# A change to a kernel

A Trainium2 kernel in Tile. Each change is traced through the code before it is run; then its result is given, and at the end why.

## The inputs

The reference program's inputs, by name, type and shape:

~~~text
L0_attn_x: float32 [8, 512, 256]
L0_attn_w_gate: float32 [256, 4]
L0_attn_w_q: float32 [256, 128]
L0_attn_w_k: float32 [4, 256, 128]
L0_attn_w_v: float32 [4, 256, 256]
L0_attn_w_gk1: float32 [4, 256, 16]
L0_attn_w_gk2: float32 [4, 16, 128]
L0_attn_b_gk: float32 [4, 128]
L0_attn_w_ks: float32 [256, 128]
L0_attn_w_vs: float32 [256, 256]
L0_attn_w_gk1s: float32 [256, 16]
L0_attn_w_gk2s: float32 [16, 128]
L0_attn_b_gks: float32 [128]
L0_attn_w_g: float32 [256, 256]
L0_attn_w_o: float32 [256, 256]
L0_attn_norm_w: float32 [64]
L0_ffn_Ws: float32 [256, 8]
L0_ffn_bs: float32 [8]
L0_ffn_W1: float32 [8, 256, 1024]
L0_ffn_b1: float32 [8, 1024]
L0_ffn_W2: float32 [8, 1024, 256]
L0_ffn_b2: float32 [8, 256]
~~~

## The kernel

This version passes the check below. Parts that the changes do not touch are left out, as marked.

~~~python
from contextlib import ExitStack
import concourse.bass as bass
import concourse.tile as tile
from concourse import mybir
from concourse._compat import with_exitstack
F32 = mybir.dt.float32
I32 = mybir.dt.int32
AF = mybir.ActivationFunctionType
ALU = mybir.AluOpType
AX = mybir.AxisListType
P = 128
B, S, D = 8, 512, 256
NC = S // P
# ... lines 14 to 16 left out
H, HK, HV = 4, 32, 64
DK, DV = H * HK, H * HV
# ... lines 19 to 26 left out
CH = 64
# ... lines 28 to 34 left out
E, F = 8, 1024
# ... lines 36 to 38 left out
ROW = D + E
# ... lines 40 to 143 left out
):
# ... lines 145 to 151 left out
        psum["mm"] = way_ctx.enter_context(tc.tile_pool(name=f"mm{way}", bufs=n_mm, space=PSUM))
        psum["acc"] = way_ctx.enter_context(tc.tile_pool(name=f"acc{way}", bufs=2, space=PSUM))
    def bank(name):
        return psum["mm"].tile([P, 512], F32, tag="mm", name=name)
    def aux(name):
        return psum["mm"].tile([P, 512], F32, tag="aux", bufs=2, name=name)
# ... lines 158 to 160 left out
        return psum["mm"].tile([P, 2, 512], F32, tag="pair", bufs=1, name=name)
# ... lines 162 to 169 left out
    ident, ones = C("ident"), C("ones")
# ... lines 171 to 247 left out
    def gate_and_logits(bp, sp, up, b, xnT):
        gate = bp.tile([P, NC, DV], F32, tag="gate", name=f"gate_{b}")
# ... lines 250 to 263 left out
            ls = up.tile([P, NC // 2 * DV], F32, tag="sq", name=f"ls_{b}_{i}")
# ... lines 265 to 319 left out
    def head_norms(sp, up, b, halves):
        ms = sp.tile([P, NC, H], F32, tag="ms", name=f"ms_{b}")
        for i in range(NC // 2):
            sq = up.tile([P, 2, DV], F32, tag="sq", name=f"sq_{b}_{i}")
# ... lines 324 to 331 left out
    def projected_out(up, b, xt, halves, gate, ri):
        for i in range(NC // 2):
            og = up.tile([P, 2, DV], F32, tag="og", name=f"og_{b}_{i}")
# ... lines 335 to 362 left out
    def expert_inputs(bp, sp, b, xt):
        xr = bp.tile([P, NC, ROW], F32, tag="xn", name=f"xr_{b}")
        layernorm(sp, xt, xr, f"f{b}")
        xrT = bp.tile([P, 2, S], F32, tag="xrT", bufs=1, name=f"xrT_{b}")
        transposed(xrT, xr, f"f{b}")
        rp = aux(f"rp_{b}")
# ... lines 369 to 377 left out
        re = sp.tile([P, NC, E], F32, tag="re", name=f"re_{b}")
# ... lines 379 to 384 left out
        rm = sp.tile([P, NC], F32, tag="rm", name=f"rm_{b}")
# ... lines 386 to 394 left out
    def finish(bp, sp, up, b, xt, halves, gate):
        ri = head_norms(sp, up, b, halves)
        projected_out(up, b, xt, halves, gate, ri)
        expert_inputs(bp, sp, b, xt)
    NG = 1 + M // 2
    far = cpool.tile([P, B * NG * NCH], F32, name="far")
    squares = cpool.tile([P, 2 * NS + 1], F32, name="squares")
    def attention_by_chunks():
        with ExitStack() as actx:
            wc = actx.enter_context(tc.tile_pool(name="wc", bufs=1))
            bp = actx.enter_context(tc.tile_pool(name="bp", bufs=2))
            sp = actx.enter_context(tc.tile_pool(name="sp", bufs=2))
            up = actx.enter_context(tc.tile_pool(name="up", bufs=2))
            xp = actx.enter_context(tc.tile_pool(name="xp", bufs=4))
            state = [{} for _ in range(B)]
# ... lines 410 to 413 left out
            at = wc.tile([P, NCH // 2, H, CH], F32, name="at")
# ... lines 415 to 429 left out
            def low_rank(m):
                tp = bank(f"w1t_{m}")
                for k in range(2):
                    nc.tensor.transpose(tp[:LOW, k * P : (k + 1) * P], wgk1[:, k, m, :], ident)
# ... lines 434 to 449 left out
            def turned(dst, src, name, pair=True):
                n = src.shape[1]
                both = two_banks(f"tp_{name}") if pair else None
                for k in range(2):
                    tp = both[:, k, :] if pair else aux(f"tp_{name}_{k}")
                    for c in range(n):
                        nc.tensor.transpose(tp[:, c * P : (c + 1) * P], src[:, c, k * P : (k + 1) * P], ident)
                    if not pair:
                        nc.scalar.copy(dst[:, k, :], tp[:, : n * P])
                if pair:
                    nc.scalar.copy(dst, both[:, :, : n * P])
            def a_moments(b):
                state[b]["of_a"] = moments(sp, state[b]["x"], f"a{b}")
            def a_rows(b):
                q = state[b]
                q["xn"] = bp.tile([P, NC, D], F32, tag="xn", name=f"xn_{b}")
                normalised(q["x"], q["xn"], *q["of_a"])
                q["xrows"] = dpool.tile([1 + S, D], F32, name=f"xrows_{b}")
                nc.sync.dma_start(out=q["xrows"][0:1, :], in_=zero)
                nc.sync.dma_start(out=q["xrows"][1:, :].rearrange("(c p) d -> p c d", p=P), in_=q["xn"])
                q["yrows"] = dpool.tile([1 + M * CAP, DV], F32, name=f"yrows_{b}")
                nc.sync.dma_start(out=q["yrows"][0:1, :], in_=zero)
            def a_turned(b, pair=True):
                q = state[b]
                q["xT"] = bp.tile([P, 2, S], F32, tag="xT", bufs=4, name=f"xnT_{b}")
                turned(q["xT"], q["xn"], f"a{b}", pair)
            def gate_products(b):
                q = state[b]
                q["gate"] = bp.tile([P, NC, DV + M], F32, tag="gate", bufs=3, name=f"gate_{b}")
                for c in range(NC):
                    gp = aux(f"gp_{b}_{c}")
                    for k in range(2):
                        nc.tensor.matmul(
                            gp[:, : DV + M],
# ... lines 484 to 488 left out
                    nc.scalar.copy(q["gate"][:, c, :], gp[:, : DV + M])
            def silu_log(b, i):
                q = state[b]
                ls = q["ls", i] = up.tile([P, NC // 2, DV], F32, tag="sq", name=f"ls_{b}_{i}")
                nc.scalar.activation(ls, q["gate"][:, 2 * i : 2 * i + 2, :DV], AF.Abs)
                nc.scalar.activation(ls, ls, AF.Exp, scale=-1.0)
                nc.scalar.activation(ls, ls, AF.Ln, bias=1.0)
            def silu_sum(b, i):
                q = state[b]
                ls = q["ls", i]
                nc.vector.scalar_tensor_tensor(ls, q["gate"][:, 2 * i : 2 * i + 2, :DV], 0.0, ls, ALU.min, ALU.subtract)
            def silu_exp(b, i):
                nc.scalar.activation(state[b]["ls", i], state[b]["ls", i], AF.Exp)
            def silu(b, i):
                q = state[b]
                gf = q["gate"][:, 2 * i : 2 * i + 2, :DV]
                nc.vector.tensor_tensor(gf, gf, q["ls", i], ALU.mult)
            def chosen(b):
                q = state[b]
                lg_in = q["gate"][:, :, DV:]
                mx = sp.tile([P, NC], F32, tag="mx", name=f"mx_{b}")
                nc.vector.tensor_reduce(mx, lg_in, AX.X, ALU.max)
# ... lines 511 to 527 left out
                nc.vector.tensor_reduce(sel, ahead, AX.X, ALU.add)
# ... lines 529 to 533 left out
            def counted(b):
                q = state[b]
# ... lines 536 to 544 left out
            def placed(b):
                q = state[b]
# ... lines 547 to 572 left out
            def who_product(b):
                q = state[b]
                who = q["who"] = aux(f"whoc_{b}")
# ... lines 576 to 583 left out
            def own_rows(b):
                q = state[b]
# ... lines 586 to 594 left out
            def spread_product(b):
                q = state[b]
                q["spread"] = aux(f"sprdc_{b}")
# ... lines 598 to 604 left out
            def kept_rows(b):
                q = state[b]
# ... lines 607 to 614 left out
                nc.vector.tensor_reduce(q["src_f"], pick, AX.X, ALU.add)
            def kept_tokens(b, *pairs):
                q = state[b]
                for n in pairs:
                    if n % 2 == 0:
                        q["xc", n // 2] = bp.tile([P, NC, D], F32, tag="xc", name=f"xc_{b}_{n // 2}")
                    src = bp.tile([P, 2], I32, tag="src", bufs=4, name=f"src_{b}_{n}")
# ... lines 622 to 624 left out
            def output_places(b):
                q = state[b]
# ... lines 627 to 630 left out
                nc.vector.tensor_reduce(tot, rw, AX.X, ALU.add)
# ... lines 632 to 640 left out
                nc.vector.tensor_reduce(two[:, 0, :], at_row, AX.X, ALU.max)
                nc.vector.tensor_reduce(two[:, 1, :], at_row, AX.X, ALU.add)
                nc.vector.tensor_tensor(two[:, 1, :], two[:, 1, :], two[:, 0, :], ALU.subtract)
                q["two"] = two
                wts = q["wts"] = bp.tile([P, 2, NC], F32, tag="wts", name=f"wts_{b}")
# ... lines 646 to 649 left out
                nc.vector.tensor_reduce(wts[:, 0, :], at_row, AX.X, ALU.add)
                nc.vector.tensor_reduce(wts[:, 1, :], rw, AX.X, ALU.add)
                nc.vector.tensor_tensor(wts[:, 1, :], wts[:, 1, :], wts[:, 0, :], ALU.subtract)
            def outputs_of(b, *tiles):
                q = state[b]
                for c in tiles:
                    y = q["y", c] = bp.tile([P, 2, DV], F32, tag="y", bufs=NC, name=f"y_{b}_{c}")
                    dst = bp.tile([P, 2], I32, tag="dst", bufs=4, name=f"dst_{b}_{c}")
                    nc.vector.tensor_copy(dst, q["two"][:, :, c])
                    for i in range(2):
                        gathered(y[:, i, :], q["yrows"], dst[:, i : i + 1])
            HALVES = range(NC // 2)
            def combined(b, halves=HALVES):
                q = state[b]
                for j in halves:
                    for c in (2 * j, 2 * j + 1):
                        o = q["o"][:, c, :]
                        for i in range(2):
                            nc.vector.scalar_tensor_tensor(
                                o, q["y", c][:, i, :], q["wts"][:, i, c : c + 1], o, ALU.mult, ALU.add
                            )
# ... lines 671 to 676 stand in the diff
                    ms = sp.tile([P, 2 * H], F32, tag="ms", name=f"ms_{b}_{j}")
                    nc.vector.tensor_reduce(ms, q["sq", j].rearrange("p c (h v) -> p (c h) v", h=H), AX.X, ALU.add)
                    q["ri", j] = inv_sqrt(sp, ms, 1.0 / HV, 2 * H, f"o{b}_{j}")
            def o_gated(b, halves=HALVES):
                q = state[b]
                for j in halves:
                    og = q["og", j] = up.tile([P, 2, DV], F32, tag="og", name=f"og_{b}_{j}")
                    nc.vector.tensor_tensor(
                        og.rearrange("p c (h v) -> p (c h) v", h=H),
                        q["o"][:, 2 * j : 2 * j + 2, :].rearrange("p c (h v) -> p (c h) v", h=H),
                        q["ri", j].unsqueeze(2).to_broadcast([P, 2 * H, HV]),
                        ALU.mult,
                    )
                    nc.vector.tensor_tensor(og, og, q["gate"][:, 2 * j : 2 * j + 2, :DV], ALU.mult)
            def o_turned(b, halves=HALVES):
                q = state[b]
                both = two_banks(f"otp_{b}_{halves[0]}")
                if halves[0] == 0:
                    q["ot"] = up.tile([P, 2, 4 * P], F32, tag="ot", bufs=1, name=f"ot_{b}")
                for j in halves:
                    for n in range(4):
                        nc.tensor.transpose(
                            both[:, j, n * P : (n + 1) * P], q["og", j][:, n // 2, n % 2 * P : (n % 2 + 1) * P], ident
                        )
                js = slice(halves[0], halves[-1] + 1)
                nc.scalar.copy(q["ot"][:, js, :], both[:, js, :])
            def o_projected(b, halves=HALVES):
                q = state[b]
                for j in halves:
                    yp = q["yp", j] = aux(f"yp_{b}_{j}")
                    for i in range(2):
                        for k in range(2):
                            n = 2 * i + k
                            nc.tensor.matmul(
                                yp[:, i * D : (i + 1) * D],
# ... lines 712 to 716 left out
            def residual(b, halves=HALVES):
                q = state[b]
                for j in halves:
                    xh = q["x"][:, 2 * j : 2 * j + 2, :].rearrange("p c d -> p (c d)")
                    nc.vector.tensor_tensor(xh, q["yp", j], xh, ALU.add)
                cs = slice(2 * halves[0], 2 * halves[-1] + 2)
                nc.sync.dma_start(out=out[b].rearrange("(c p) d -> p c d", p=P)[:, cs, :], in_=q["x"][:, cs, :])
            def f_moments(b, halves=HALVES):
                for j in halves:
                    state[b]["of_f", j] = moments(sp, state[b]["x"][:, 2 * j : 2 * j + 2, :], f"f{b}_{j}")
            def f_rows(b, halves=HALVES):
                q = state[b]
                if halves[0] == 0:
                    q["xr"] = bp.tile([P, NC, ROW], F32, tag="xn", name=f"xr_{b}")
                for j in halves:
                    cs = slice(2 * j, 2 * j + 2)
                    normalised(q["x"][:, cs, :], q["xr"][:, cs, :], *q["of_f", j])
            def f_turned(b, halves=HALVES):
                q = state[b]
# ... lines 736 to 742 stand in the diff
                for c in range(2 * halves[0], 2 * halves[-1] + 2):
                    for k in range(2):
                        nc.tensor.matmul(
                            rp[:, c * E : (c + 1) * E],
                            lhsT=q["xrT"][:, k, c * P : (c + 1) * P],
                            rhs=wsel[:, k, :],
                            start=(k == 0),
                            stop=(k == 1),
                        )
            def f_exps(b, halves=HALVES):
                q = state[b]
                c0, n = 2 * halves[0], 2 * len(halves)
                re = q["re"] = sp.tile([P, n, E], F32, tag="re", name=f"re_{b}_{c0}")
                nc.vector.tensor_tensor(
                    re,
                    q["rp"][:, c0 * E : (c0 + n) * E].rearrange("p (c e) -> p c e", c=n),
                    bsel.unsqueeze(1).to_broadcast([P, n, E]),
                    ALU.add,
                )
                rm = q["rm"] = sp.tile([P, n], F32, tag="rm", name=f"rm_{b}_{c0}")
                nc.vector.tensor_reduce(rm, re, AX.X, ALU.max)
                nc.vector.tensor_tensor(re, re, rm.unsqueeze(2).to_broadcast([P, n, E]), ALU.subtract)
                nc.scalar.activation(re, re, AF.Exp)
            def f_shares(b, halves=HALVES):
                q = state[b]
                c0, n = 2 * halves[0], 2 * len(halves)
                re, rm, xr = q["re"], q["rm"], q["xr"][:, c0 : c0 + n, :]
                nc.vector.tensor_reduce(rm, re, AX.X, ALU.add)
                nc.vector.reciprocal(rm, rm)
                nc.vector.tensor_tensor(xr[:, :, D:], re, rm.unsqueeze(2).to_broadcast([P, n, E]), ALU.mult)
                lo = b * NC % (NT // 2) + c0
                nc.vector.tensor_copy(prob[:, b * 2 // B, :, lo : lo + n].rearrange("p e c -> p c e"), xr[:, :, D:])
                nc.sync.dma_start(out=rows_v[:, b * NC + c0 : b * NC + c0 + n, :], in_=xr)
# ... lines 776 to 790 stand in the diff
                    for m, ts in [(M, slice(0, S))] if same else self.mems:
                        for k in range(2):
                            nc.tensor.matmul(
                                pp[:, ts], lhsT=w(k, m), rhs=self.xT[:, k, ts], start=(k == 0), stop=(k == 1)
                            )
                    return pp
                def tokens(self):
                    u = self.u
                    if self.gi == 0:
                        return
                    self.xT = bp.tile([P, 2, S], F32, tag="xT", bufs=4, name=f"xcT_{u}")
                    turned(self.xT, state[self.b]["xc", self.gi - 1], f"c{u}", False)
                def gates(self):
                    u = self.u
                    if self.gi == 0:
                        self.xT = state[self.b]["xT"]
                    zp = self.projected(lambda k, m: wgk[:, k, m, :], "zp", False)
                    self.az = az = up.tile([P, S], F32, tag="az", bufs=1, name=f"az_{u}")
                    self.rz = rz = up.tile([P, S], F32, tag="rz", bufs=1, name=f"rz_{u}")
# ... lines 810 to 815 left out
                def values(self):
                    self.vals = vbuf[self.i % 2]
                    for i in range(NC // 2):
                        vp = acc_bank(f"vp_{self.u}_{i}")
                        for j in range(2):
                            n = 2 * i + j
                            m = self.mems[n * len(self.mems) // NC][0]
                            for k in range(2):
                                nc.tensor.matmul(
                                    vp[:, j * DV : (j + 1) * DV],
# ... lines 826 to 830 left out
                        for j in range(2):
                            js = slice(j * CH, (j + 1) * CH)
# ... lines 833 to 835 left out
                def decays(self):
                    u, b, gi = self.u, self.b, self.gi
# ... lines 838 to 844 left out
                    self.ka = up.tile([P, S], F32, tag="ka", bufs=1, name=f"ka_{u}")
                    nc.scalar.activation(self.ka, gs, AF.Exp, scale=1.0 / GATE_NORM)
                    self.qa = up.tile([P, S], F32, tag="qa", name=f"qa_{u}")
                    nc.scalar.activation(self.qa, gs, AF.Exp, scale=-1.0 / GATE_NORM)
                    lo = (b * NG + gi) * NCH
                    nc.vector.tensor_tensor(far[:, lo : lo + NCH], mid, g3[:, :, CH - 1], ALU.max)
                    self.wm = wms[gi]
# ... lines 852 to 855 left out
                    nc.scalar.activation(
                        self.wm.rearrange("p v (r c) -> p v r c", r=r)[:, :, :, :used],
                        step.rearrange("p (r c) -> p r c", r=r)[:, :, :used].unsqueeze(1).to_broadcast([P, HV, r, used]),
# ... lines 859 to 866 left out
                def heads_apart(self):
                    self.qh = qh = up.tile([P, 2, S], F32, tag="qh", name=f"qh_{self.u}")
                    for i in range(2):
                        nc.scalar.activation(qh[:, i, :], self.qa, AF.Copy, scale=C("odd")[:, i : i + 1])
                def scores(self):
# ... lines 872 to 874 left out
                    half = CH // 2
                    for c in range(NCH):
                        i, p = c % 2, c // 2
                        for r in range(2):
                            lo = c * CH + r * half
                            js = slice(i * CH + r * half, i * CH + (r + 1) * half)
                            for g in range(2):
                                hs = slice(g * P // 2, (g + 1) * P // 2)
                                queries = self.qh[hs, :, c * CH : (c + 1) * CH]
                                out_ = sc[g][js, p]
                                if r == 1:
                                    queries = queries[:, :, half:].unsqueeze(2).to_broadcast([P // 2, 2, 2, half])
                                    out_ = out_.rearrange("p h (r t) -> p h r t", r=2)
                                nc.tensor.matmul(out_, lhsT=ka[hs, lo : lo + half], rhs=queries, start=True, stop=True)
# ... lines 889 to 894 left out
                def turned_keys(self):
                    tp = bank(f"ktp_{self.u}")
                    for n in range(NC):
                        nc.tensor.transpose(tp[:, n * P : (n + 1) * P], self.ka[:, n * P : (n + 1) * P], ident)
                    self.kn = up.tile([P, S], F32, tag="kn", bufs=1, name=f"kn_{self.u}")
                    nc.scalar.copy(self.kn, tp)
                def direct(self):
                    self.op = [acc_bank(f"op_{self.u}_{g}").rearrange("p (n f) -> p n f", f=P) for g in range(2)]
                    for i in range(2):
                        for c in range(NCH):
                            p, js = c // 2, slice(c % 2 * CH, (c % 2 + 1) * CH)
                            for g in range(2):
                                h = 2 * g + i
                                nc.tensor.matmul(
                                    self.op[g][self.half(g, c), p, i * HV : (i + 1) * HV],
                                    lhsT=at[js, p, h, :],
                                    rhs=self.vals[js, p, c % 2, h * HV : (h + 1) * HV],
                                    start=(i == 0 and p == 0),
                                    stop=False,
                                    skip_group_check=True,
                                )
                def states(self):
# ... lines 917 to 919 left out
                    for p in range(NC):
                        for h in range(H):
                            hs = slice(h * HK, (h + 1) * HK)
                            nc.tensor.matmul(
                                kvs[hs, 2 * p : 2 * p + 2, :],
                                lhsT=kn[:, p * P + h * HK : p * P + (h + 1) * HK],
                                rhs=vals[:, p, :, h * HV : (h + 1) * HV],
# ... lines 927 to 929 left out
                    us = up.tile([P, HV, NCH], F32, tag="us", bufs=1, name=f"us_{u}")
                    nc.vector.tensor_tensor_scan(
                        us.rearrange("p v c -> p (v c)"),
                        kv,
                        self.wm.rearrange("p v c -> p (v c)"),
                        0.0,
                        ALU.add,
                        ALU.mult,
                    )
                    self.st = up.tile([P, NCH, 2, HV], F32, tag="st", bufs=1, name=f"st_{u}")
                    for i in range(2):
                        nc.scalar.activation(
                            self.st[:, :, i, :], us.rearrange("p v c -> p c v"), AF.Copy, scale=C("odd")[:, i : i + 1]
# ... lines 943 to 948 stand in the diff
                            nc.tensor.matmul(
                                self.op[g][self.half(g, c), c // 2, :],
                                lhsT=self.qa[hs, c * CH : (c + 1) * CH],
                                rhs=self.st[hs, c - 1].rearrange("p i v -> p (i v)"),
                                start=False,
# ... lines 954 to 959 stand in the diff
                        nc.vector.tensor_copy(og[i * CH : (i + 1) * CH, :, P:], self.op[1][self.half(1, i)])
                    if gi == 0:
                        state[b]["o"] = og
                        return
                    nc.sync.dma_start(
                        out=state[b]["yrows"][1 + (gi - 1) * S : 1 + gi * S, :].rearrange("(n p) f -> p n f", p=P), in_=og
                    )
            def weight_square(n):
                w = wq if n == 2 * NS else (wk, wv)[n % 2][:, :, n // 2, :]
                size = 2 * (DV if n % 2 and n < 2 * NS else DK)
# ... lines 970 to 976 stand in the diff
            def put(i, slot, rank, fn, *args):
                slots.setdefault((i, slot), []).append((rank, fn, args))
            def run(i, slot):
                for _, fn, args in sorted(slots.pop((i, slot), []), key=lambda w: w[0]):
                    fn(*args)
            for g in groups[2:]:
                put(g.i - 2, "B", 0, g.tokens)
# ... lines 984 to 990 stand in the diff
                    put(NG * b - 5, "W", 9, a_rows, b)
                put(i - 3, "A", 0, a_turned, b, b < B - 1)
                put(i - 3, "B", 1, gate_products, b)
                put(i - 3, "W", 2, chosen, b)
                put(i - 2, "A", 1, counted, b)
                put(i - 2, "V", 0, placed, b)
                put(i - 2, "D", 0, who_product, b)
                put(i - 2, "S", 0, own_rows, b)
                put(i - 2, "Y", 0, spread_product, b)
                put(i - 2, "W", 1, kept_rows, b)
                put(i - 2, "W", 1, kept_tokens, b, 0)
                put(i - 2, "W", 6, kept_tokens, b, 1)
                put(i - 1, "V", 3, kept_tokens, b, 2)
                put(i - 1, "W", 0, kept_tokens, b, 3)
                put(i - 2, "W", 5, output_places, b)
                for n in range(2):
                    put(NG * b - 2, "X", 2, silu_log, b, n)
                    put(NG * b - 2, "W", 7, silu_sum, b, n)
# ... lines 1009 to 1015 stand in the diff
                put(i + 1, "Y", 1, outputs_of, b, 3)
                put(i + 1, "W", 4, combined, b)
                put(i + 2, "V", 1, o_norms, b)
                put(i + 2, "W", 2, o_gated, b)
                put(i + 3, "A", 1, o_turned, b)
# ... lines 1021 to 1032 stand in the diff
                if i > 0:
                    if n:
                        n.gates()
                    run(i, "A")
                    if n:
                        n.logs()
                        n.values()
                    run(i, "V")
                g.scores()
                g.turned_keys()
                if i > 0:
                    run(i, "B")
                    if n:
                        n.decays()
                    run(i, "X")
                g.direct()
                run(i, "D")
                g.states()
                run(i, "S")
                if i > 0 and n:
                    n.keys_and_queries()
                run(i, "Y")
                g.carried()
                if i == 0:
                    run(i, "A")
# ... lines 1058 to 1061 left out
                    run(i, "V")
                    run(i, "B")
                    n.decays()
                    run(i, "X")
# ... lines 1066 to 1068 left out
                run(i, "W")
# ... lines 1070 to 1091 left out
                low_rank(m)
            a_moments(1)
            a_rows(1)
            output_places(0)
            b1p = bank("b1p")
            nc.tensor.transpose(b1p[:, : E * NF], b1r, ident[: E * NF, : E * NF])
            nc.vector.tensor_copy(b1s, b1p[:, : E * NF])
            for i in range(2):
                silu_log(0, i)
                silu_sum(0, i)
                silu_exp(0, i)
                silu(0, i)
            in_turn(groups[0])
# ... lines 1105 to 1118 stand in the diff
            bp = actx.enter_context(tc.tile_pool(name="bpb", bufs=2))
            sp = actx.enter_context(tc.tile_pool(name="spb", bufs=2))
            up = actx.enter_context(tc.tile_pool(name="upb", bufs=1))
            xp = actx.enter_context(tc.tile_pool(name="xpb", bufs=3))
            xs = {0: load_x(xp, 0)}
            wgk2b = wb_.tile([ONE_ROW + 1, NS, DK], F32, name="wgk2b")
            nc.gpsimd.memset(wgk2b, 0.0)
            for m in range(NS):
                up2, bias = (w_gk2[m], b_gk[m : m + 1, :]) if m < M else (w_gk2s, b_gks.unsqueeze(0))
                nc.scalar.dma_start(out=wgk2b[m * LOW : (m + 1) * LOW, m, :], in_=up2)
                nc.scalar.dma_start(out=wgk2b[ONE_ROW : ONE_ROW + 1, m, :], in_=bias)
            more = wb_.tile([P, P + DV], F32, name="more")
            nc.sync.dma_start(out=more, in_=consts[:, n_first:])
# ... lines 1132 to 1135 left out
            at = [wb_.tile([P, H, P], F32, name=f"atb{i}") for i in range(n_at)]
            qbd = [wb_.tile([P, H, S], F32, name=f"qbd{i}") for i in range(n_q)]
            low_t = [wb_.tile([ONE_ROW + 1, S], F32, name=f"low_t{i}") for i in range(2)]
# ... lines 1139 to 1143 left out
            for b in range(B):
                if b + 1 < B:
                    xs[b + 1] = load_x(xp, b + 1)
                xt = xs.pop(b)
                xn = bp.tile([P, NC, D], F32, tag="xn", name=f"xnb_{b}")
                layernorm(sp, xt, xn, f"ab{b}")
                xnT = bp.tile([P, 2, S], F32, tag="xnT", name=f"xnTb_{b}")
                transposed(xnT, xn, f"ab{b}")
                gate, lg = gate_and_logits(bp, sp, up, b, xnT)
# ... lines 1153 to 1158 left out
                qs = bp.tile([P, S], F32, tag="qs", name=f"qs_{b}")
# ... lines 1160 to 1171 left out
                vals = [bp.tile([P, NS, DV], F32, tag="vals", bufs=6, name=f"vals_{b}_{c}") for c in range(NC)]
                for c in range(NC):
                    for i in range(3):
                        n = 2 if i < 2 else 1
                        vp = bank(f"vpb_{b}_{c}_{i}")
                        for k in range(2):
                            nc.tensor.matmul(
                                vp[:, : n * DV],
# ... lines 1180 to 1184 left out
                        for j in range(n):
                            m = 2 * i + j
                            scale = kept[:, c, m : m + 1] if m < M else 1.0
                            nc.scalar.activation(vals[c][:, m, :], vp[:, j * DV : (j + 1) * DV], AF.Copy, scale=scale)
                op = [acc_bank(f"op_{b}_{i}").rearrange("p (c f) -> p c f", c=2) for i in range(NC // 2)]
                for m in range(NS):
# ... lines 1191 to 1200 left out
                    lz = up.tile([P, S], F32, tag="lz", name=f"lz_{u}")
# ... lines 1202 to 1236 left out
                    keys = up.tile([P, S], F32, tag="keys", name=f"keys_{u}")
                    nc.scalar.copy(keys, kp)
                    kt = up.tile([P, S], F32, tag="kt", name=f"kt_{u}")
                    for i in range(2):
                        hs = slice(i * HS, (i + 1) * HS)
                        nc.vector.tensor_tensor(kt[:, hs], keys[:, hs], dec[i][:, NL + 1, :], ALU.mult)
                    qm = qs
                    if m < M:
                        wb = bank(f"wb_{u}")
                        for c in range(NC):
                            nc.tensor.matmul(
                                wb[:, c * P : (c + 1) * P],
                                lhsT=rw[:, c, m : m + 1].to_broadcast([P, P]),
                                rhs=ident,
# ... lines 1251 to 1253 left out
                        qm = up.tile([P, S], F32, tag="qm", name=f"qm_{u}")
                        nc.vector.tensor_tensor(qm, wb, qs, ALU.mult)
                    qt = up.tile([P, S], F32, tag="qt", name=f"qt_{u}")
                    for i in range(2):
                        hs = slice(i * HS, (i + 1) * HS)
                        nc.gpsimd.tensor_tensor(qt[:, hs], qm[:, hs], dec[i][:, NL, :], ALU.mult)
                    qk = up.tile([P, S], F32, tag="qk", bufs=1, name=f"qk_{u}")
                    nc.gpsimd.tensor_tensor(qk, qm, keys, ALU.mult)
                    qb = qbd[(b * NS + m) % n_q]
                    for h in range(H):
                        hs = slice(h * HK, (h + 1) * HK)
# ... lines 1265 to 1269 left out
                    for c in range(NC - 1):
                        nc.tensor.transpose(tp[:, c * P : (c + 1) * P], kt[:, c * P : (c + 1) * P], ident)
                    kn = up.tile([P, (NC - 1) * P], F32, tag="kn", name=f"kn_{u}")
                    nc.scalar.copy(kn, tp[:, : (NC - 1) * P])
                    state = [None]
                    for c in range(NC - 1):
                        if c % 2 == 0:
                            kv = bank(f"kv_{u}_{c}")
                        add = kv[:, (c % 2) * DV : (c % 2 + 1) * DV]
                        nc.tensor.matmul(add, lhsT=kn[:, c * P : (c + 1) * P], rhs=vals[c][:, m, :], start=True, stop=True)
                        st = up.tile([P, DV], F32, tag=f"st{c}", name=f"st_{u}_{c}")
                        nc.vector.tensor_tensor(st, add, heads_c, ALU.mult)
                        if c > 0:
                            end = dec[c // 2][:, NL, (c % 2 + 1) * P - 1 : (c % 2 + 1) * P]
                            nc.vector.scalar_tensor_tensor(st, state[c], end, st, ALU.mult, ALU.add)
                        state.append(st)
                    for c in range(NC):
                        cs = slice(c * P, (c + 1) * P)
                        rel = dec[c // 2][:, :NL, (c % 2) * P : (c % 2 + 1) * P]
                        kd = up.tile([P, NL, P], F32, tag="kd", name=f"kd_{u}_{c}")
                        nc.gpsimd.tensor_tensor(kd, keys[:, cs].unsqueeze(1).to_broadcast([P, NL, P]), rel, ALU.mult)
                        qd = up.tile([P, NL, H, P // 2], F32, tag="qd", name=f"qd_{u}_{c}")
                        for l, size in enumerate(BLOCKS):
                            n, half = P // size, size // 2
                            second = rel[:, l, :].rearrange("p (n t) -> p n t", t=size)[:, :, half:]
                            eng = nc.gpsimd if l % 2 else nc.vector
                            eng.tensor_tensor(
                                qd[:, l].rearrange("p h (n t) -> p h n t", t=half),
                                qb[:, :, cs].rearrange("p h (n t) -> p h n t", t=size)[:, :, :, half:],
                                second.unsqueeze(1).to_broadcast([P, H, n, half]),
# ... lines 1300 to 1303 left out
                        for l, size in enumerate(BLOCKS):
                            n, half = P // size, size // 2
# ... lines 1306 to 1315 left out
                            nc.vector.copy_predicated(
                                a.rearrange("p h (n t) -> p h n t", t=size)[:, :, :, half:],
                                keep_b[:, l * P // 2 : (l + 1) * P // 2]
                                .rearrange("p (n t) -> p n t", t=half)
                                .unsqueeze(1)
                                .to_broadcast([P, H, n, half]),
                                sc.rearrange("p (h n t) -> p h n t", h=H, t=half),
                            )
                        sc = ap[:, 256 : 256 + H]
                        nc.tensor.matmul(sc, lhsT=qk[:, c * P : (c + 1) * P], rhs=C("head"), start=True, stop=True)
                        nc.vector.copy_predicated(
                            a,
                            keep_b[:, NL * P // 2 : KEEP_CH].unsqueeze(1).to_broadcast([P, H, P]),
                            sc.unsqueeze(2).to_broadcast([P, H, P]),
                        )
                        o = op[c // 2][:, c % 2, :]
                        for h in range(H):
                            nc.tensor.matmul(
                                o[:, h * HV : (h + 1) * HV],
                                lhsT=a[:, h, :],
                                rhs=vals[c][:, m, h * HV : (h + 1) * HV],
                                start=(m == 0 and c % 2 == 0 and h == 0),
                                stop=(m == NS - 1 and c == 0 and h == H - 1),
                                skip_group_check=True,
                            )
                        if c > 0:
                            nc.tensor.matmul(
                                o,
                                lhsT=qt[:, c * P : (c + 1) * P],
                                rhs=state[c],
                                start=False,
                                stop=(m == NS - 1),
                                skip_group_check=True,
                            )
                finish(bp, sp, up, b, xt, op, gate)
    def experts(way, beside=None):
        with ExitStack() as ectx:
# ... lines 1353 to 1397 left out
                    nc.tensor.matmul(total[:, :3], lhsT=C("same"), rhs=count, start=True, stop=True)
# ... lines 1399 to 1429 left out
            nc.tensor.matmul(room[:, :2], lhsT=C("same"), rhs=rhs_a, start=True, stop=False)
# ... lines 1431 to 1453 left out
            def find_tokens(e):
# ... lines 1455 to 1472 left out
                for n in range(NT):
                    j = n % 4
                    nc.tensor.matmul(
# ... lines 1476 to 1480 left out
                        skip_group_check=True,
# ... lines 1482 to 1614 left out
~~~

## The check

Each version is built for the chip and then run in the instruction-level simulator with its race detector on. The run must end, and the outputs must be finite and agree with the reference within bounds. A version can fail by a data race, a semaphore race, a deadlock, NaN or inf, wrong values, a read of memory that it has not written, or a refusal by the build. The simulator fills memory that was never written with NaN and refuses most reads of bytes that still belong to an earlier tile. Tile gives a tile its slot at its first write; tiles of one tag take their slots in the order in which the code first writes them, while other ready work may be reordered; a deadlock over slots is found when the kernel is built.

## Change 1, to the kernel above

~~~diff
--- before.py
+++ after.py
@@ -671,6 +671,34 @@
                     sq = q["sq", j] = up.tile([P, 2, DV], F32, tag="sq", name=f"sq_{b}_{j}")
                     half = q["o"][:, 2 * j : 2 * j + 2, :]
                     nc.gpsimd.tensor_tensor(sq, half, half, ALU.mult)
+            def y_sums(b, *tiles):
+                q = state[b]
+                if tiles[0] == 0:
+                    q["ysum"] = bp.tile([P, NC, DV], F32, tag="o_s", name=f"ysum_{b}")
+                for c in tiles:
+                    y = q["y", c]
+                    nc.vector.tensor_scalar(y[:, 0, :], y[:, 0, :], q["wts"][:, 0, c : c + 1], None, ALU.mult)
+                    nc.vector.scalar_tensor_tensor(
+                        q["ysum"][:, c, :], y[:, 1, :], q["wts"][:, 1, c : c + 1], y[:, 0, :], ALU.mult, ALU.add
+                    )
+            def squares_and_gates(b, halves):
+                q = state[b]
+                for j in halves:
+                    cs = slice(2 * j, 2 * j + 2)
+                    q["sq", j] = up.tile([P, 2, DV], F32, tag="sq", name=f"sq_{b}_{j}")
+                    q["og", j] = up.tile([P, 2, DV], F32, tag="og", name=f"og_{b}_{j}")
+                    for g in range(2):
+                        fs = slice(g * P, (g + 1) * P)
+                        half = q["op"][g][:, cs, :]
+                        nc.scalar.activation(q["sq", j][:, :, fs], half, AF.Square)
+                        nc.vector.tensor_tensor(q["og", j][:, :, fs], half, q["gate"][:, cs, fs], ALU.mult)
+            def o_scaled(b, halves):
+                q = state[b]
+                for j in halves:
+                    og = q["og", j].rearrange("p c (h v) -> p (c h) v", h=H)
+                    nc.vector.tensor_tensor(
+                        og, og, q["ri", j].unsqueeze(2).to_broadcast([P, 2 * H, HV]), ALU.mult
+                    )
             def o_norms(b, halves=HALVES):
                 q = state[b]
                 for j in halves:
@@ -736,7 +764,7 @@
                 if halves[0] == 0:
                     q["xrT"] = bp.tile([P, 2, S], F32, tag="xrT", bufs=1, name=f"xrT_{b}")
                 cs = slice(2 * halves[0], 2 * halves[-1] + 2)
-                turned(q["xrT"][:, :, cs.start * P : cs.stop * P], q["xr"][:, cs, :], f"f{b}_{halves[0]}")
+                turned(q["xrT"][:, :, cs.start * P : cs.stop * P], q["xr"][:, cs, :], f"f{b}_{halves[0]}", b != B - 2)
             def f_logits(b, halves=HALVES):
                 q = state[b]
                 rp = q["rp"] = aux(f"rp_{b}_{halves[0]}")
@@ -776,15 +804,15 @@
             class Group:
                 def __init__(self, i, b, gi):
                     self.i, self.b, self.gi = i, b, gi
+                    self.last = gi == 0 and b == B - 1
                     self.u = f"{b}_{gi}"
                     if gi == 0:
                         self.mems, self.runs = [(M, slice(0, S))], [range(NCH)]
                     else:
                         self.mems = [(2 * gi - 2 + i, slice(i * CAP, (i + 1) * CAP)) for i in range(2)]
                         self.runs = [range(i * NCH // 2, (i + 1) * NCH // 2) for i in range(2)]
-                @staticmethod
-                def half(g, c):
-                    i = c % 2 if g == 0 else 1 - c % 2
+                def half(self, g, c):
+                    i = c % 2 if g == 0 or self.last else 1 - c % 2
                     return slice(i * CH, (i + 1) * CH)
                 def projected(self, w, name, same):
                     pp = bank(f"{name}_{self.u}")
@@ -943,6 +971,16 @@
                         )
                 def carried(self):
                     u, b, gi = self.u, self.b, self.gi
+                    if self.last:
+                        for g in range(2):
+                            nc.tensor.matmul(
+                                self.op[g],
+                                lhsT=ident,
+                                rhs=state[b]["ysum"][:, :, g * P : (g + 1) * P],
+                                start=False,
+                                stop=False,
+                                skip_group_check=True,
+                            )
                     for c in (c for run in self.runs for c in run[1:]):
                         for g in range(2):
                             hs = slice(g * P // 2, (g + 1) * P // 2)
@@ -954,6 +992,9 @@
                                 stop=True,
                                 skip_group_check=True,
                             )
+                    if self.last:
+                        state[b]["op"] = self.op
+                        return
                     og = bp.tile([P, NC, DV], F32, tag="o_s" if gi == 0 else "o_m", name=f"o_{u}")
                     nc.scalar.copy(og[:, :, :P], self.op[0])
                     for i in range(2):
@@ -970,7 +1011,7 @@
                 sq = up.tile([P, 2 * DV], F32, tag="og", name=f"wsq_{n}")
                 sqv = sq[:, :size].rearrange("p (k f) -> p k f", k=2)
                 nc.scalar.activation(sqv, w, AF.Square, accum_out=squares[:, n : n + 1])
-            kinds = [(b, gi) for b in range(B - 1) for gi in range(NG)] + [(B - 1, gi) for gi in (1, 2, 0)]
+            kinds = [(b, gi) for b in range(B) for gi in (range(NG) if b < B - 2 else (1, 2, 0))]
             groups = [Group(i, *kind) for i, kind in enumerate(kinds)]
             n_groups = len(groups)
             slots = {}
@@ -984,7 +1025,7 @@
             for n in range(2 * NS + 1):
                 put(n + 1, "X", 9, weight_square, n)
             for b in range(1, B):
-                i = NG * b - (b == B - 1)
+                i = NG * b - (b >= B - 2)
                 if b > 1:
                     put(NG * b - 6, "W", 1, load, b)
                     put(NG * b - 5, "W", 4, a_moments, b)
@@ -1009,7 +1050,7 @@
                     put(NG * b - 1, "X", 2, silu_exp, b, n)
                     put(NG * b - 1, "W", 1, silu, b, n)
             for b in range(B - 1):
-                i = NG * b + 2
+                i = NG * b + 2 - (b == B - 2)
                 put(i, "W", 8, outputs_of, b, 0)
                 put(i + 1, "V", 3, outputs_of, b, 1)
                 put(i + 1, "X", 0, outputs_of, b, 2)
@@ -1021,12 +1062,20 @@
                 put(i + 3, "B", 2, o_projected, b)
                 put(i + 3, "W", 2, residual, b)
                 put(i + 3, "W", 3, f_moments, b)
-                put(i + 4, "W", 0, f_rows, b)
-                put(i + 5, "A", 0, f_turned, b)
-                put(i + 5, "B", 2, f_logits, b)
-                put(i + 5, "W", 0, f_exps, b)
-                put(i + 5, "W", 3, f_shares, b)
-            put(n_groups - 2, "W", 9, outputs_of, B - 1, *range(NC))
+                if b < B - 2:
+                    put(i + 4, "W", 0, f_rows, b)
+                    put(i + 5, "A", 0, f_turned, b)
+                    put(i + 5, "B", 2, f_logits, b)
+                    put(i + 5, "W", 0, f_exps, b)
+                    put(i + 5, "W", 3, f_shares, b)
+            for slot, work in (("V", f_rows), ("B", f_turned), ("D", f_logits), ("S", f_exps), ("Y", f_shares)):
+                put(n_groups - 1, slot, 1, work, B - 2)
+            put(n_groups - 2, "W", 1, outputs_of, B - 1, 0)
+            put(n_groups - 2, "W", 9, outputs_of, B - 1, 1)
+            put(n_groups - 1, "V", 2, outputs_of, B - 1, 2)
+            put(n_groups - 1, "B", 0, outputs_of, B - 1, 3)
+            put(n_groups - 1, "S", 2, y_sums, B - 1, 0, 1)
+            put(n_groups - 1, "Y", 0, y_sums, B - 1, 2, 3)
             def in_turn(g):
                 i = g.i
                 n = groups[i + 1] if i + 1 < n_groups else None
@@ -1105,14 +1154,13 @@
             with tc.manual_schedule():
                 for g in groups[1:]:
                     in_turn(g)
-            for i, slot in sorted(slots):
-                run(i, slot)
-            for work in (combined, o_norms, o_gated, o_turned, o_projected, residual, f_moments, f_rows, f_turned):
-                for j in HALVES:
-                    work(B - 1, range(j, j + 1))
-            for j in HALVES:
-                for work in (f_logits, f_exps, f_shares):
-                    work(B - 1, range(j, j + 1))
+                assert not slots
+                for work in (
+                    squares_and_gates, o_norms, o_scaled, o_turned, o_projected, residual,
+                    f_moments, f_rows, f_turned, f_logits, f_exps, f_shares,
+                ):
+                    for j in HALVES:
+                        work(B - 1, range(j, j + 1))
     def attention_by_blocks():
         with ExitStack() as actx:
             wb_ = actx.enter_context(tc.tile_pool(name="wb", bufs=1))
~~~

### Trace

1. The hunks in order.
 - New `y_sums` writes `ysum` (bp, tag `o_s`) and `y` in place. `squares_and_gates` reads PSUM `q["op"]` and writes tags `sq` and `og`. `o_scaled` rescales `og`.
 - `f_turned` takes the non-pair path (tag `aux`) for b = 6.
 - `half` becomes a method, unswapped for the last group.
 - `carried` adds two identity matmuls for the last group and keeps its PSUM in `state`.
 - `kinds` gives b = 6 the order (1, 2, 0).
 - The input-side puts of b = 6 use i = 17.
 - The output-side puts of b = 6 use i = 19.
 - f work of b = 6 moves into turn 23. The outputs of b = 7 move to turns 22 and 23.
 - The tail now runs inside `tc.manual_schedule()` after `assert not slots`.

2. Sizes. The value loop of the block way gives NS = 5 and M = 4, so NG = 3 and n_groups = 24. Groups 15, 16, 17 are (5,0), (5,1), (5,2). Groups 18, 19, 20 are (6,1), (6,2), (6,0). Groups 21, 22, 23 are (7,1), (7,2), (7,0).

3. Are the inputs of b = 6 ready? `a_rows` runs in 13 W and `a_turned` in 14 A. Kept tokens 0 and 1 run in 15 W, 2 in 16 V and 3 in 16 W. `tokens` of group 18 runs in 16 B and needs `xc` 0. That of group 19 runs in 17 B and needs `xc` 1. `silu` is in 17 W and the gate is first multiplied in 21 W. Every producer precedes its reader.

4. Tag `xT`, four slots. `xnT_6` (14 A) now lives until group 20 is prepared in turn 19. At 17 B the live tiles are `xnT_6`, `xcT_6_1`, `xnT_7` and the new `xcT_6_2`, exactly four. `xcT_5_1` and `xcT_5_2` were finished in turns 15 and 16. At 19 B `xcT_6_2` has been used up in turn 18, so `xcT_7_1` has a slot.

5. Tags `gate`, `xn`, `o_s`, `y`, `wts`. `gate_7` (17 B) follows the last read of `gate_4` in 16 W. `xr_6` (23 V) follows `f_shares(4)` in 19 W. `ysum` (23 S) follows `o_gated(5)` in 19 W. `wts_6` is written at 15 W rank 5, after `combined(4)` at rank 4, and `wts_7` at 18 W rank 5, after `combined(5)`. `y_7_0` (22 W) follows `combined(6)` in 20 W.

6. Last group's PSUM. With `self.last`, chunk c lands in partitions (c%2)*64 of both banks, so row p of block c//2 is token order, the same as `ysum[:, :, g*P:(g+1)*P]`. In `direct`, the starts are c = 0 and c = 1 with i = 0, one per 64-partition half of each bank. Each clears its own quadrants. All eight chunks and both i write every column before the identity product adds to it with `start=False`. Its output is 4*128 = 512 fp32, one bank.

7. Could the unswapped half put two row tiles in one bank and quadrant? In `direct`, bank 1 gets rows c%2 into half c%2, so each half has a single row tile. In `carried`, g picks both the row tile and the bank, so two concurrent row tiles write different banks. The identity product uses all rows and overlaps either tile's row groups. This is consistent with the PSUM page of the Trainium skill, which names different row tiles of one tiling mode writing one bank × quadrant at the same time as the collision.

8. New operands. `y_sums` is VectorE on SBUF. `squares_and_gates` reads one PSUM input per instruction and writes SBUF. ScalarE and VectorE read the same bank, which Tile orders as two engines within one tensor. `sq`, `og` and `op` are all written before `o_norms`, `o_scaled` and `o_turned` read them.

9. Output side of b = 6, i = 19. Outputs are at 19 W, 20 V, 20 X and 20 Y. `combined` is at 20 W, after group 20's `carried`. `o_norms` is at 21 V, `o_gated` at 21 W, `o_turned` at 22 A, `o_projected` at 22 B rank 2, and `residual` at 22 W rank 2.
 For b = 5, i = 17: `f_rows` is at 21 W, `f_turned` at 22 A, `f_logits` at 22 B rank 2, and `f_exps` at 22 W rank 0. The two batches now meet in (22, B).

10. Does tag `aux` hold both? It is `tile([P, 512], F32, tag="aux", bufs=2)`. `run` sorts by rank with a stable sort, and b = 5 was put first, so `f_logits(5)` comes first. `rp = q["rp"] = aux(...)` takes one slot, and its reader is `f_exps(5)` in 22 W. Then `o_projected(6)` runs `yp = q["yp", j] = aux(...)` for j = 0 and j = 1. `yp_6_0` takes the second slot until `residual` in 22 W. `yp_6_1` is a third live tile and finds no slot.

11. Did the earlier timetable meet this? There, i = 3b+2: `o_projected(b)` is in turn 3b+5 and `f_logits(b)` in 3b+7. These fall in residues 2 and 1 modulo 3, so they never share a turn. For b = 6 it was turn 23 against 22 for `f_logits(5)`. In 3b+7, `who` and `spread` are successive partners of `rp`, never more than two live. The overlap comes only from `- (b == B - 2)`.

12. Can the wait be met? The first `yp_6_1` matmul needs the slot of `rp_5`, released by the VectorE read in `f_exps(5)`, slot W. (The slot of `yp_6_0` is freed later still, by `residual`.) In turn 22, between B and W stand `g.direct()` and `g.states()`. The latter's VectorE `tensor_tensor_scan` reads `kv`, made by TensorE matmuls that come after `yp_6_1` in the code. These turns run under `tc.manual_schedule()`, taken as keeping the written order on each engine. TensorE waits at `yp_6_1` for `f_exps`. VectorE must first finish the scan, which waits for TensorE products behind `yp_6_1`. That is a cycle.
 A scheduler free to hoist `f_exps(5)` could escape it, since that work needs only `rp`, `bsel` and small tiles. The manual block speaks against such hoisting.

13. Remaining place, turn 23. `f_turned(6)` uses two `aux` tiles, each copied at once. `rp_6` is made in D and read in S. `y_sums` precedes `carried`. Nothing there holds three `aux` tiles.

14. Weighing. The last group's added accumulation and layout hold together. The fault is three live `aux` tiles in two slots in turn 22, with the release behind the blocked TensorE work in the written order. It depends on shapes and the timetable alone, not on data or timing. The expected first failure is a slot deadlock, found when the kernel is built.

Verdict before the run: it deadlocks (chance of passing: 10 in 100).

### Result

The version deadlocked.

~~~text
DeadlockException: Deadlock detected!
Tile yp_6_1_6567 (needed by I-6568, InstMatmult from kernel.py::738) is waiting for a slot of tag 'aux' of pool 'mm' (bufs=2); all of that tag's slots are held by rp_5_0_6553, yp_6_0_6562.
If the tiles on a line above must be live at the same time, raise bufs= for their tag or give some of them another tag.
  line 1659, in kernel: with _tile.TileContext(nc) as tc:
~~~

## Trying a fix

Steps 10 and 12 name this fault: `rp_5_0` and `yp_6_0` hold both `aux` slots, so `yp_6_1` waits. `f_exps(5)` must precede `o_projected(6)`. Separately, the new tail runs both `f_logits` before either `f_exps`, overwriting `q["rp"]`, then `q["re"]` and `q["rm"]`.

~~~diff
--- before.py
+++ after.py
@@ -1067,5 +1067,5 @@
                     put(i + 5, "A", 0, f_turned, b)
                     put(i + 5, "B", 2, f_logits, b)
-                    put(i + 5, "W", 0, f_exps, b)
+                    put(i + 5, "B", 2, f_exps, b)
                     put(i + 5, "W", 3, f_shares, b)
             for slot, work in (("V", f_rows), ("B", f_turned), ("D", f_logits), ("S", f_exps), ("Y", f_shares)):
@@ -1158,7 +1158,10 @@
                 for work in (
                     squares_and_gates, o_norms, o_scaled, o_turned, o_projected, residual,
-                    f_moments, f_rows, f_turned, f_logits, f_exps, f_shares,
+                    f_moments, f_rows, f_turned,
                 ):
                     for j in HALVES:
+                        work(B - 1, range(j, j + 1))
+                for j in HALVES:
+                    for work in (f_logits, f_exps, f_shares):
                         work(B - 1, range(j, j + 1))
     def attention_by_blocks():
~~~

With equal rank and a stable sort, turn 22 B runs `f_logits(5)`, `f_exps(5)`, `o_projected(6)`: the read of `rp_5_0` now precedes the scan, and two `yp` tiles fit. In the tail each half finishes its softmax before the next half replaces the shared entries, so no unwritten `rp` columns are read. `re` and `rm` live longer, within two slots. Left-out tiles of the shifted turns remain the main risk. Chance of passing: 80 in 100.

The patched version passed the check.

The run confirms that the build now orders everything and that the outputs agree; it was not run on a chip. The patch cures the slot fault but moves `f_exps` for all six batches below `B - 2`, though only batch 5 met it. "must precede" is too strong: a tag with a free slot for `yp` would also do, and so would more `bufs` if PSUM has a bank to spare, which rests on left-out lines (`n_mm`). The tail's hunk was tested only together with the other; that it is needed follows from the printed code, not from a run.

## Why change 1 failed

Within a written order, a tile whose tag has no free slot can take one only if some holder's last readers do not stand behind work that waits on that tile. The `bufs` count comes from the code and the message. Before the change, the two projections and the logits of the neighbouring batch stood in different turns. In the tail, one shared `state` entry served two halves, so each half has to be finished before the next replaces it; the old loop kept that order.

On a chip. The build stops while the instructions are being ordered, so no program exists and nothing reaches a chip.

The trace in hindsight. The forecast was right. Steps 10 and 12 decided it. One statement is too broad: step 11 says that in turn 3b+7 of the earlier timetable `who` and `spread` are successive partners of `rp`. They belong to batch b+3, so this holds for b up to 3. For b = 4 they fall in turn 3*7-1-2 = 18, while `f_logits(4)` is in 19, and for b = 5 there is no batch b+3. Its conclusion, "never more than two live", stands. Step 8 names `op` among what `o_norms`, `o_scaled` and `o_turned` read; only `squares_and_gates` reads it.

Step 12 rested on a guess that `tc.manual_schedule()` keeps the written order; the result agrees with it. NS = 5 and M = 4 in step 2 were inferred. The trace also passed over the tail's new nesting, in which the second `f_logits` replaces `q["rp"]` before the first `f_exps` reads it. The build stopped first, so no run showed that fault; the patched version restores the old nesting.

To carry over. When a timetable change shifts one batch's turn relative to its neighbours, list for each slot the tiles of a shared tag that are live together and compare with `bufs`, including where each holder's last reader runs. When loops are swapped, check also which shared entries the next pass overwrites.
